# Transformer block with decayed linear attention and a gated feed-forward layer

A Trainium2 kernel in raw Bass, and a series of changes to it. Each change is traced through the code, then its result is given.

The kernel runs 16 groups of 256 tokens, each as two 128-token blocks, through layer norm, decayed linear attention, a gated output projection and a gated feed-forward layer. The tensor engine walks `RING`, a software pipeline in which one body works on steps of neighbouring groups and rotates them over three PSUM banks in `main`; scores, weight transposes and attention outputs use `sc_ps` and `o_ps`. The scalar engine evacuates PSUM, applies activations and writes fp16 high parts; the vector engine writes the low parts, norms, masks and state, and the sync engine loads and stores. Body -1 also prepares weights and row tables, and the down weights follow in body 0. Everything is ordered by hand-counted semaphores, most of which rise by a fixed number per group.

## The inputs

The reference program's inputs, by name, type and shape:

~~~text
L0_attn_x: float32 [4, 1024, 512]
L0_attn_slope_rate: float32 [16, 1, 1]
L0_attn_W_qkvu: float32 [2048, 512]
L0_attn_W_out: float32 [512, 512]
L0_ffn_gate_w: float32 [1408, 512]
L0_ffn_up_w: float32 [1408, 512]
L0_ffn_down_w: float32 [512, 1408]
L0_ffn_gate_s: float32 [1408]
L0_ffn_up_s: float32 [1408]
L0_ffn_down_s: float32 [512]
~~~

## The kernel

This version passes the check below. Parts that the changes do not touch are left out, as marked.

~~~python
from contextlib import ExitStack
import concourse.bass as bass
from concourse import mybir
F32 = mybir.dt.float32
F16 = mybir.dt.float16
I32 = mybir.dt.int32
ALU = mybir.AluOpType
ACT = mybir.ActivationFunctionType
AX_X = mybir.AxisListType.X
P = 128
B, T, D = 4, 1024, 512
H, DH = 16, 32
HPG = P // DH
HG = H // HPG
DC = D // P
FF = 1408
FC = FF // P
C = 128
NC = T // C
TB = 2
GT = TB * C
NG = B * T // GT
LN_EPS, RMS_EPS = 1e-5, 1e-6
X_UP = 2.0 ** 10
W_UP = 2.0 ** 14
XW_DOWN = 1.0 / (X_UP * W_UP)
TINY = 2.0 ** -30
EXPONENT = 0x7F800000
MAGNITUDE = 0x7FFFFFFF
RSQRT_SEED = float(0x5F3759DF)
C_IDENT, C_BLOCK, C_REV, C_KEEP = 0, P, 2 * P, 2 * P + 1
N_CONST = C_KEEP + NG
S_REL, S_MASK, S_POS, S_HEAD = (i * P for i in range(4))
N_SETUP = 4 * P
RAW_RING = 8
RING = [("kt", 0, 0), ("down", 0, -1), ("ln1", 0, 1), ("ln1", 1, 1), ("st", 0, 0), ("kt", 1, 0),
# ... lines 37 to 39 left out
PER = {"kt": 2, "down": 2, "st": 2, "ln1": 2, "ln2": 2, "q": 2, "k": 2, "ms": 1, "v": 2, "wo": 2, "u": 2, "gu": FC}
NBANK = 3
def build_program(nc, x, slope, w_qkvu, w_out, gate_w, up_w, down_w, gate_s, up_s, down_s, consts, setup_consts, out):
    with ExitStack() as ctx:
        def sb(name, shape, dt=F32):
            return ctx.enter_context(nc.sbuf_tensor(name, [P] + shape, dt))
        def sem(name):
            return ctx.enter_context(nc.semaphore(name))
# ... lines 48 to 125 left out
        main = [ctx.enter_context(nc.psum_tensor(f"main{i}", [P, 512], F32)) for i in range(NBANK)]
        sc_ps = [ctx.enter_context(nc.psum_tensor(f"scores{i}", [P, HG * C], F32)) for i in range(HPG)]
        o_ps = ctx.enter_context(nc.psum_tensor("o_ps", [P, HG * C], F32))
# ... lines 129 to 155 left out
        def present(i, off, kind="body"):
            return not isinstance(i, int) or 0 <= i + off < NG
        def val(kind, i, off, idx):
            return (i + off) * PER[kind] + idx + 1
# ... lines 160 to 178 left out
        SOURCES = {"q": (w_qkvu, wq_t, pw_q, 16, 4), "g": (gate_w, wg_t, pw_g, FC, 4), "u": (up_w, wu_t, pw_u, FC, 4),
                   "o": (w_out, wo_t, pw_o, DC, 4), "d": (down_w, wd_t, pw_d, DC, 1)}
        ORDER = (("q", 0), ("q", 4), ("q", 8), ("q", 12), ("g", 0), ("g", 4), ("o", 0), ("g", 8),
                 ("u", 0), ("u", 4), ("u", 8)) + tuple(("d", t) for t in range(DC))
        GROUPS = [(n,) + SOURCES[n][0:3] + (t0, min(SOURCES[n][4], SOURCES[n][3] - t0)) for n, t0 in ORDER]
        FIRST = {n: [g[0] for g in GROUPS].index(n) for n in "qguod"}
        TILES_BEFORE = [sum(g[5] for g in GROUPS[:gi]) for gi in range(len(GROUPS) + 1)]
        SETS = [(gi, t, b0, min(4, (FC if g[0] == "d" else DC) - b0)) for gi, g in enumerate(GROUPS)
                for t in range(g[5]) for b0 in range(0, FC if g[0] == "d" else DC, 4)]
        SETS_BEFORE = [sum(1 for s in SETS if s[0] < gi) for gi in range(len(GROUPS) + 1)]
        TABLES = (("v", DC), ("u", DC), ("o", DC), ("h", FC), ("d", DC))
        ROUNDS = {n: sum(-(-m // 4) for _, m in TABLES[:t + 1]) for t, (n, _) in enumerate(TABLES)}
        def sets_of(gi):
            return range(SETS_BEFORE[gi], SETS_BEFORE[gi + 1])
# ... lines 193 to 204 left out
        def is_body(i, n):
            return isinstance(i, int) and i == n
# ... lines 207 to 210 left out
        def _(sp):
            sp.dma_start(x_in[:], x_v[:, :, 0, :]).then_inc(x_loaded, 16)
            def load_tile(n):
                gi = max(g for g in range(len(GROUPS)) if TILES_BEFORE[g] <= n)
                row = (GROUPS[gi][4] + n - TILES_BEFORE[gi]) * P
                sp.dma_start(ring_raw[:, n % RAW_RING, :], GROUPS[gi][1][row:row + P, :]).then_inc(w_loaded[n % RAW_RING], 16)
            for n in range(4):
                load_tile(n)
            sp.dma_start(cst[:], consts).then_inc(c_loaded, 16)
            sp.dma_start(slope_row[0:1, :], slope.rearrange("h a b -> (a b) h")).then_inc(c_loaded, 16)
            sp.dma_start(slope_hg[0:HPG, :], slope.rearrange("(g j) a b -> j (g a b)", j=HPG),
                         allow_slow_non_contiguous=True).then_inc(c_loaded, 16)
            sp.dma_start(scst, setup_consts).then_inc(c_loaded, 16)
            for n in range(4, RAW_RING):
                load_tile(n)
            sp.dma_start(ffn_s[:, 0, :], gate_s.rearrange("(c p) -> p c", p=P),
                         allow_slow_non_contiguous=True).then_inc(small_loaded, 16)
            sp.dma_start(ffn_s[:, 1, :], up_s.rearrange("(c p) -> p c", p=P),
                         allow_slow_non_contiguous=True).then_inc(small_loaded, 16)
            sp.dma_start(down_sc[:], down_s.rearrange("(c p) -> p c", p=P),
                         allow_slow_non_contiguous=True).then_inc(small_loaded, 16)
            sp.dma_start(x_res[:], x_v[:, :, 0, :]).then_inc(res_loaded, 16)
            for n in range(RAW_RING, TILES_BEFORE[FIRST["d"]]):
                sp.wait_ge(p_pe, n - RAW_RING + 1)
                load_tile(n)
            def load_down(t):
                sp.dma_start(raw_tile(FIRST["d"] + t, 0), down_w[t * P:(t + 1) * P, :]).then_inc(wd_loaded[t], 16)
            def body(i):
                if is_body(i, 0):
                    sp.wait_ge(p_pe, SETS_BEFORE[FIRST["d"]])
                    sp.wait_ge(tables_done, 1)
                    load_down(0)
                    load_down(1)
                if present(i, 2):
                    sp.wait_ge(pe["ln1"], TB * (i + 1) + TB)
                    sp.dma_start(x_in[:], x_v[:, :, i + 2, :]).then_inc(x_loaded, 16)
                if present(i, -1):
                    sp.wait_ge(final, TB * (i - 1) + TB)
                    sp.dma_start(out_v[:, :, i - 1, :], x2[:]).then_inc(stored, 16)
                if is_body(i, 0):
                    sp.wait_ge(g_lo, 1)
                    load_down(2)
                    load_down(3)
                if present(i, 1) and not is_body(i, -1):
                    sp.wait_ge(pe["ln2"], TB * i + TB)
                    sp.dma_start(x_res[:], x_v[:, :, i + 1, :]).then_inc(res_loaded, 16)
            over(sp, body, 2)
            sp.wait_ge(stored, 16 * NG)
        @block.tensor
        def _(te):
# ... lines 261 to 263 left out
            nc.tensor.matmul(o_ps[:, H:H + HG], scst[0:HPG, S_HEAD:S_HEAD + P], slope_hg[0:HPG, :],
                             start=True, stop=True, skip_group_check=True).then_inc(s_pe, 1)
            rounds = [0]
            def row_table(src, cols, banks=(o_ps,)):
                for n, c0 in enumerate(range(0, cols, 4)):
                    if len(banks) == 1 and rounds[0]:
                        te.wait_ge(row_copied, rounds[0])
                    for c in range(min(4, cols - c0)):
                        last = nc.tensor.matmul(banks[n][:, c * P:(c + 1) * P],
                                                src[:, c0 + c:c0 + c + 1].to_broadcast([P, P]), ident,
                                                start=True, stop=True, skip_group_check=True)
                    last.then_inc(row_made, 1)
                    rounds[0] += 1
            def transpose_rows(gi):
                for n in sets_of(gi):
                    _, t, b0, nb = SETS[n]
                    te.wait_ge(p_scaled, TILES_BEFORE[gi] + t + 1)
                    if n >= HPG:
                        te.wait_ge(p_lo, n - HPG + 1)
                    if n == SETS_BEFORE[FIRST["d"]]:
                        te.wait_ge(probs_done, TB)
                    for b in range(nb):
                        last = nc.tensor.transpose(sc_ps[n % HPG][:, b * P:(b + 1) * P],
                                                   raw_tile(gi, t)[:, (b0 + b) * P:(b0 + b + 1) * P], ident)
                    last.then_inc(p_pe, 1)
            def setup_before(k, i):
                kind, idx = RING[k][0:2]
                if is_body(i, -1) and idx == 0 and kind in ("q", "k", "v", "u"):
# ... lines 292 to 294 left out
                    if kind == "v":
                        te.wait_ge(sc_ready, 3)
                        te.wait_ge(slopes_ready, 1)
                        row_table(sc_qk[:, 8:12], DC)
                    transpose_rows(g + 1)
                    if kind == "v":
                        te.wait_ge(p_inv, 4)
                        row_table(pw_q[:, 12:16], DC)
                    te.wait_ge(p_lo, SETS_BEFORE[g + 1])
                if is_body(i, 0):
                    if (kind, idx) == ("wo", 0):
                        transpose_rows(FIRST["d"])
                    if (kind, idx) == ("ln2", 0):
                        transpose_rows(FIRST["d"] + 1)
                    if (kind, idx) == ("gu", 4):
                        transpose_rows(FIRST["d"] + 2)
                    if (kind, idx) == ("gu", 8):
                        transpose_rows(FIRST["d"] + 3)
            TERMS = ((0, 0), (0, 1), (1, 0))
            def feature_major(ps, w, a, o0):
                for c in range(DC):
                    for n, (s, m) in enumerate(TERMS):
                        last = nc.tensor.matmul(ps, w[s][:, c, o0:o0 + P], a[m][:, c, :],
                                                start=(c == 0 and n == 0), stop=(c == DC - 1 and n == 2))
                return last
            def token_major(ps, a, b, w, o0, chunks):
                for c in range(chunks):
                    for n, (s, m) in enumerate(TERMS):
                        last = nc.tensor.matmul(ps, a[s][:, c, b * C:(b + 1) * C], w[m][:, c, o0:o0 + D],
                                                start=(c == 0 and n == 0), stop=(c == chunks - 1 and n == 2))
                return last
            def use(k, i):
                kind, idx, off = RING[k]
                if not present(i, off):
                    return
                setup_before(k, i)
                ps = main[k % NBANK]
                bank_free(te, k, i)
                tok = slice(idx * C, (idx + 1) * C)
                if kind == "kt":
                    te.wait_ge(freed["k"], val("k", i, 0, 1))
                    for g in range(HG):
                        last = nc.tensor.transpose(ps[:, g * P:(g + 1) * P], k_t[:, g, tok], ident)
                elif kind in ("ln1", "ln2"):
                    n = 0 if kind == "ln1" else 1
                    te.wait_ge(ln_done[n], TB * (i + off) + idx + 1)
                    for c in range(DC):
                        last = nc.tensor.transpose(ps[:, c * P:(c + 1) * P], (x_in, x_res)[n][:, idx, c * P:(c + 1) * P],
                                                   ident)
                elif kind == "down":
                    te.wait_ge(h_lo, (i - 1) * FC + FC)
                    last = token_major(ps[:], h_t, idx, wd_t, 0, FC)
                elif kind == "st":
                    te.wait_ge(freed["kt"], val("kt", i, 0, idx))
                    for g in range(HG):
                        last = nc.tensor.matmul(ps[:, g * P:(g + 1) * P], k_dec[:, g * P:(g + 1) * P],
                                                v[:, idx, g * P:(g + 1) * P], start=True, stop=True,
                                                skip_group_check=True)
                elif kind in ("q", "k", "u"):
                    te.wait_ge(freed["ln1"], val("ln1", i, 1, 1))
                    base = {"q": 0, "k": D, "u": 3 * D}[kind] + idx * 2 * P
                    for half in range(2):
                        last = feature_major(ps[:, half * GT:(half + 1) * GT], wq_t, xn_t, base + half * P)
                elif kind == "v":
                    te.wait_ge(freed["ln1"], val("ln1", i, 1, 1))
                    last = token_major(ps[:], xn_t, idx, wq_t, 2 * D, DC)
                elif kind == "ms":
                    te.wait_ge(o_sq_sum, i + 1)
                    nc.tensor.matmul(ps[:, 0:GT], ones[:], rms[:, 0, :], start=True, stop=True)
                    for b in range(TB):
                        last = nc.tensor.matmul(ps[:, GT + b:GT + b + 1], rms[:, 0, b * C:(b + 1) * C], ones[:, 0:1],
                                                start=True, stop=True, skip_group_check=True)
                elif kind == "wo":
                    te.wait_ge(g_lo, i + 1)
                    last = token_major(ps[:], g_t, idx, wo_t, 0, DC)
                elif kind == "gu":
                    te.wait_ge(freed["ln2"], val("ln2", i, 0, 1))
                    feature_major(ps[:, 0:GT], wg_t, g_t, idx * P)
                    last = feature_major(ps[:, GT:2 * GT], wu_t, g_t, idx * P)
                last.then_inc(pe[kind], 1)
            def scores(b, i):
                if not present(i, 0):
                    return
                te.wait_ge(freed["q"], val("q", i, 0, 1))
                if b > 0 or not (isinstance(i, int) and i == 0):
                    te.wait_ge(probs_done, TB * i + b)
                tok = slice(b * C, (b + 1) * C)
                for g in range(HG):
                    for j in range(HPG):
                        rows = slice(j * DH, (j + 1) * DH)
                        last = nc.tensor.matmul(sc_ps[j][:, g * C:(g + 1) * C], k_t[rows, g, tok], q_t[rows, g, tok],
                                                start=True, stop=True, skip_group_check=True)
                last.then_inc(pe_scores, 1)
            def outputs(b, i):
                if not present(i, 0):
                    return
                te.wait_ge(q_dec_done, TB * i + b + 1)
                te.wait_ge(probs_done, TB * i + b + 1)
                te.wait_ge(freed["v"], val("v", i, 0, 1))
                if not (isinstance(i, int) and i == 0):
                    te.wait_ge(st_done, TB * (i - 1) + b + 1)
                if b > 0 or not (isinstance(i, int) and i == 0):
                    te.wait_ge(o_read, TB * i + b)
                for g in range(HG):
                    nc.tensor.matmul(o_ps[:, g * C:(g + 1) * C], state[:, b, g, :], q_dec[:, g, :],
                                     start=(g == 0), stop=False, skip_group_check=True)
                for g in range(HG):
                    for j in range(HPG):
                        last = nc.tensor.matmul(o_ps[j * DH:(j + 1) * DH, g * C:(g + 1) * C],
                                                v[:, b, g * P + j * DH:g * P + (j + 1) * DH],
                                                probs[:, j, g * C:(g + 1) * C], start=False, stop=True,
                                                skip_group_check=True)
                last.then_inc(pe_o, 1)
            def body(i):
                for k, (kind, idx, off) in enumerate(RING):
                    if kind == "st":
                        outputs(idx, i)
                    use(k, i)
                    if kind == "kt":
                        scores(idx, i)
                    if k == 0 and is_body(i, 0):
                        te.wait_ge(row_copied, ROUNDS["h"])
                if is_body(i, -1):
                    for g in range(FIRST["g"] + 1, FIRST["d"]):
                        transpose_rows(g)
                        if g == FIRST["o"]:
                            te.wait_ge(p_inv, g + 1)
                            row_table(pw_o, DC)
                    te.wait_ge(sc_ready, 4)
                    te.wait_ge(row_copied, ROUNDS["o"])
                    te.wait_ge(freed["v"], TB)
                    te.wait_ge(freed["u"], 2)
                    row_table(h_unit, FC, (o_ps, main[1], main[2]))
                    te.wait_ge(p_lo, SETS_BEFORE[FIRST["d"]])
                if is_body(i, 0):
                    te.wait_ge(sc_ready, 5)
                    te.wait_ge(o_read, TB)
                    row_table(pw_d, DC)
                    te.wait_ge(row_copied, ROUNDS["d"])
                    te.wait_ge(p_lo, len(SETS))
            over(te, body)
        @block.scalar
        def _(act):
            def decay_tables(part):
                if part == 0:
                    act.wait_ge(slopes_ready, 1)
                for j in ((0, 1), (2, 3), ())[part]:
                    for g in range(HG):
                        h = g * HPG + j
                        nc.scalar.activation(decay[:, j, g, :], rel, ACT.Exp, scale=nslope[:, h:h + 1])
                if part == 2:
                    for g in range(HG):
                        nc.scalar.activation(q_decay[:, g, :], scst[:, S_POS:S_POS + P], ACT.Exp,
                                             scale=nslope[:, H + g:H + g + 1])
                    nc.scalar.activation(chunk_decay[:], nslope[:, H:H + HG], ACT.Exp, scale=float(C))
                    nc.scalar.activation(k_decay[:], nslope[:, 0:H], ACT.Exp,
                                         scale=cst[:, C_REV:C_REV + 1]).then_inc(act_tables, 1)
            rounds = [0]
            def copy_table(dst, cols, banks=(o_ps,), scale=1.0):
                for n, c0 in enumerate(range(0, cols, 4)):
                    m = min(4, cols - c0)
                    rounds[0] += 1
                    act.wait_ge(row_made, rounds[0])
                    nc.scalar.activation(dst[:, c0 * P:(c0 + m) * P], banks[n % len(banks)][:, 0:m * P], ACT.Copy,
                                         scale=scale).then_inc(row_copied, 1)
            def hi_parts(gi):
                _, _, dst, _, t0, _ = GROUPS[gi]
                for n in sets_of(gi):
                    _, t, b0, nb = SETS[n]
                    act.wait_ge(p_pe, n + 1)
                    o0 = (t0 + t) * P
                    nc.scalar.activation(dst[0][:, b0:b0 + nb, o0:o0 + P],
                                         sc_ps[n % HPG][:, 0:nb * P].rearrange("p (b o) -> p b o", b=nb),
                                         ACT.Copy, scale=W_UP).then_inc(p_hi, 1)
            def body(i):
                def product_silus(kind):
                    if not present(i, 1):
                        return
                    dst, base = (q_t, 0) if kind == "q" else (k_t, 4)
                    if is_body(i, -1):
                        if kind == "q":
                            hi_parts(0)
                        hi_parts(1 if kind == "q" else 2)
                        act.wait_ge(sc_ready, 1 if kind == "q" else 2)
                    for idx in range(2):
                        k = RING.index((kind, idx, 1))
                        act.wait_ge(pe[kind], val(kind, i, 1, idx))
                        if idx == 0 and not (isinstance(i, int) and i < 0):
                            act.wait_ge(pe_scores, TB * i + TB)
                            act.wait_ge(q_dec_done, TB * i + TB)
                        for half in range(2):
                            c = 2 * idx + half
                            last = nc.scalar.activation(dst[:, c, :], main[k % NBANK][:, half * GT:(half + 1) * GT],
                                                        ACT.Silu, scale=sc_qk[:, base + c:base + c + 1])
                        last.then_inc(freed[kind], 1)
                def output_out(b):
                    act.wait_ge(pe_o, TB * i + b + 1)
                    ops = o_ps[:].rearrange("p (g t) -> p g t", g=HG)
                    if b == 0 and not (isinstance(i, int) and i == 0):
                        act.wait_ge(g_lo, i)
                    nc.scalar.activation(o_t[:, :, b * C:(b + 1) * C], ops, ACT.Copy).then_inc(o_read, 1)
                if present(i, 1):
                    for t in range(TB):
                        act.wait_ge(pe["ln1"], val("ln1", i, 1, t))
                        if t == 0 and not (isinstance(i, int) and i < 0):
                            act.wait_ge(pe["u"], val("u", i, 0, 1))
                        k = RING.index(("ln1", t, 1))
                        nc.scalar.activation(xn_t[0][:, :, t * C:(t + 1) * C],
                                             main[k % NBANK][:].rearrange("p (c t) -> p c t", c=DC),
                                             ACT.Copy, scale=X_UP).then_inc(ln1_hi, 1)
                if present(i, 0):
                    output_out(0)
                product_silus("q")
                if present(i, 0):
                    output_out(1)
                    act.wait_ge(pe_o, TB * i + TB)
                    act.wait_ge(o_read, TB * i + TB)
                    nc.scalar.activation(o_sq, o_t, ACT.Square).then_inc(o_sq_done, 1)
                if present(i, 0):
                    act.wait_ge(g_done, i + 1)
                    if not (isinstance(i, int) and i == 0):
                        act.wait_ge(pe["gu"], val("gu", i, -1, FC - 1))
                    nc.scalar.activation(g_t[0][:], o_t, ACT.Copy).then_inc(g_hi, 1)
                product_silus("k")
                if is_body(i, 0):
                    hi_parts(FIRST["d"])
                if is_body(i, -1):
                    copy_table(v_row, DC)
                    hi_parts(3)
                    copy_table(u_row, DC)
                    hi_parts(4)
                def u_out(idx):
                    if not present(i, 1):
                        return
                    k = RING.index(("u", idx, 1))
                    act.wait_ge(pe["u"], val("u", i, 1, idx))
                    if idx == 0 and not (isinstance(i, int) and i < 0):
                        act.wait_ge(ou_done, i + 1)
                    nc.scalar.activation(u_t[:, 2 * idx:2 * idx + 2, :],
                                         main[k % NBANK][:].rearrange("p (h t) -> p h t", h=2),
                                         ACT.Copy, scale=XW_DOWN).then_inc(freed["u"], 1)
                u_out(0)
                if is_body(i, -1):
                    u_out(1)
                if is_body(i, -1):
                    for g in range(FIRST["g"] + 1, FIRST["d"]):
                        hi_parts(g)
                        if g == FIRST["o"]:
                            copy_table(o_row, DC, scale=1.0 / W_UP)
                        if g <= FIRST["g"] + 3:
                            decay_tables(g - FIRST["g"] - 1)
                    copy_table(h_row, FC, (o_ps, main[1], main[2]))
                if is_body(i, 0):
                    hi_parts(FIRST["d"] + 1)
                if present(i, 0):
                    for t in range(TB):
                        k = RING.index(("ln2", t, 0))
                        act.wait_ge(pe["ln2"], val("ln2", i, 0, t))
                        if t == 0:
                            act.wait_ge(pe["wo"], val("wo", i, 0, 1))
                        nc.scalar.activation(g_t[0][:, :, t * C:(t + 1) * C],
                                             main[k % NBANK][:].rearrange("p (c t) -> p c t", c=DC),
                                             ACT.Copy, scale=X_UP).then_inc(ln2_hi, 1)
                if not is_body(i, -1):
                    u_out(1)
                if present(i, 0):
                    if is_body(i, 0):
                        act.wait_ge(sc_ready, 4)
                    def hidden_hi(c):
                        act.wait_ge(h32_done, i * FC + c + 1)
# ... lines 565 to 581 left out
        def _(dve):
            ts, tt, stt = nc.vector.tensor_scalar, nc.vector.tensor_tensor, nc.vector.scalar_tensor_tensor
            count = [0]
            def link(ins):
                count[0] += 1
                ins.then_inc(s_chain, 1)
                dve.wait_ge(s_chain, count[0])
            nc.vector.memset(state[:], 0.0)
            link(nc.vector.memset(ones[:], 1.0))
            def lo_parts(gi):
                _, _, dst, _, t0, _ = GROUPS[gi]
                for n in sets_of(gi):
                    _, t, b0, nb = SETS[n]
                    o0 = (t0 + t) * P
                    dve.wait_ge(p_hi, n + 1)
                    stt(dst[1][:, b0:b0 + nb, o0:o0 + P],
                        sc_ps[n % HPG][:, 0:nb * P].rearrange("p (b o) -> p b o", b=nb), W_UP,
                        dst[0][:, b0:b0 + nb, o0:o0 + P], ALU.mult, ALU.subtract).then_inc(p_lo, 1)
            def power_of_two(dst, src, inv):
                link(ts(dst, src, TINY, None, ALU.max))
                link(ts(dst.bitcast(I32), dst.bitcast(I32), EXPONENT, None, ALU.bitwise_and))
                return nc.vector.reciprocal(inv, dst)
            def row_scales(gi):
                name, _, _, pw, t0, tiles = GROUPS[gi]
                for t in range(tiles):
                    if name in "od":
                        dve.wait_ge(p_mult, t0 + t + 1 + (DC if name == "d" else 0))
                    else:
                        raw_loaded(dve, gi, t)
                    last = nc.vector.tensor_reduce(small[:, 3, t:t + 1], raw_tile(gi, t), axis=AX_X, op=ALU.max,
                                                   apply_absolute_value=True)
                link(last)
                if gi >= 2:
                    dve.wait_ge(p_scaled, TILES_BEFORE[gi - 1])
                power_of_two(pw[:, t0:t0 + tiles], small[:, 3, 0:tiles], small[:, 4 + gi % 2, 0:tiles]).then_inc(p_inv, 1)
            def decay_tables():
                dve.wait_ge(s_pe, 1)
                ts(nslope[:], o_ps[:, 0:H + HG], -1.0, None, ALU.mult).then_inc(slopes_ready, 1)
            def decay_mask():
                dve.wait_ge(act_tables, 1)
                tt(decay[:].rearrange("p j g m -> p (j g) m"), decay[:].rearrange("p j g m -> p (j g) m"),
                   mask.unsqueeze(1).to_broadcast([P, H, C]), ALU.mult).then_inc(tables_done, 1)
            def qkv_scales(g):
                ts(sc_qk[:, 4 * g:4 * g + 4], pw_q[:, 4 * g:4 * g + 4], XW_DOWN, None, ALU.mult).then_inc(sc_ready, 1)
            def ffn_scales():
                dve.wait_ge(small_loaded, 48)
                for s in range(2):
                    link(ts(small[:, s, :].bitcast(I32), ffn_s[:, s, :].bitcast(I32), MAGNITUDE, None, ALU.bitwise_and))
                    link(power_of_two(small[:, s, :], small[:, s, :], small[:, 6 + s, :]))
                link(tt(small[:, 2, :], small[:, 0, :], small[:, 1, :], ALU.mult))
                link(tt(small[:, 2, :], small[:, 2, :], pw_g[:], ALU.mult))
                link(stt(h_unit[:], small[:, 2, :], 2.0 ** 7, pw_u[:], ALU.mult, ALU.mult))
                link(stt(sc_gate[:], pw_g[:], XW_DOWN, ffn_s[:, 0, :], ALU.mult, ALU.mult))
                link(nc.vector.reciprocal(small[:, 2, :], pw_g[:]))
                link(tt(small[:, 2, :], small[:, 2, :], small[:, 6, :], ALU.mult))
                link(tt(small[:, 2, :], small[:, 2, :], small[:, 7, :], ALU.mult))
                stt(sc_up[:], small[:, 2, :], XW_DOWN * 2.0 ** -7, ffn_s[:, 1, :], ALU.mult, ALU.mult).then_inc(sc_ready, 1)
            class Chain:
                def __init__(self, s, n, per):
                    self.s, self.n, self.per, self.k = s, n, per, 0
# ... lines 642 to 647 left out
            def rsqrt_guess(link, y, t, vv):
                link(ts(t.bitcast(I32), vv.bitcast(I32), 1, None, ALU.logical_shift_right))
                link(ts(y.bitcast(I32), t.bitcast(I32), -1.0, RSQRT_SEED, ALU.mult, ALU.add))
# ... lines 651 to 656 left out
            def layer_norm(which, src, dst, n, last):
                link = Chain(ln_chain[which], n, 14)
                st, m = stats[:, which], mv[:, which]
                link(last)
                nc.vector.memset(wait_slot[:], 0.0)
                for b in range(TB):
                    last = nc.vector.bn_aggr(m[:, b, :], st[:, b, :])
                link(last)
                vv, t, y = (ln_y[:, which, r, :] for r in range(3))
                link(ts(vv, m[:, :, 1], LN_EPS, None, ALU.add))
                rsqrt_guess(link, y, t, vv)
                rsqrt_steps(link, y, y, t, vv)
                link.end()
                for b in range(TB):
                    ts(dst[:, b, :], src[:, b, :], m[:, b, 0:1], y[:, b:b + 1],
                       ALU.subtract, ALU.mult).then_inc(ln_done[which], 1)
            def k_decayed(b, i):
                k = RING.index(("kt", b, 0))
                dve.wait_ge(pe["kt"], val("kt", i, 0, b))
                if b > 0 or not (isinstance(i, int) and i == 0):
                    dve.wait_ge(pe["st"], TB * i + b)
                tt(k_dec.rearrange("p (h d) -> p h d", h=H), main[k % NBANK][:].rearrange("p (h d) -> p h d", h=H),
                   k_decay[:].unsqueeze(2).to_broadcast([P, H, DH]), ALU.mult).then_inc(freed["kt"], 1)
            def q_decayed(b, i):
                dve.wait_ge(freed["q"], val("q", i, 0, 1))
                if b > 0 or not (isinstance(i, int) and i == 0):
                    dve.wait_ge(pe_o, TB * i + b)
                tt(q_dec, q_t[:, :, b * C:(b + 1) * C], q_decay[:], ALU.mult).then_inc(q_dec_done, 1)
            def weigh(b, i):
                dve.wait_ge(pe_scores, TB * i + b + 1)
                if not (isinstance(i, int) and i == 0) or b > 0:
                    dve.wait_ge(pe_o, TB * i + b)
                for j in range(HPG):
                    last = tt(probs[:, j, :], sc_ps[j][:], decay[:, j].rearrange("p g m -> p (g m)"), ALU.mult)
                last.then_inc(probs_done, 1)
            def new_state(b, i):
                k = RING.index(("st", b, 0))
                n = TB * i + b
                dve.wait_ge(pe["st"], n + 1)
                if b > 0:
                    dve.wait_ge(st_done, n)
                elif present(i, -1):
                    dve.wait_ge(final, TB * (i - 1) + 1)
                keep = cst[:, bass.ds(C_KEEP + i, 1)]
                stt(kv_new[:].rearrange("p (g e) -> p g e", g=HG), main[k % NBANK][:].rearrange("p (g e) -> p g e", g=HG),
                    keep, block_mask.unsqueeze(1).to_broadcast([P, HG, P]), ALU.mult, ALU.mult).then_inc(freed["st"], 1)
                stt(kv_old[:].rearrange("p (g e) -> p g e", g=HG), state[:, b], keep,
                    chunk_decay[:].unsqueeze(2).to_broadcast([P, HG, P]), ALU.mult, ALU.mult).then_inc(st_chain, 1)
                dve.wait_ge(st_chain, n + 1)
                tt(state[:, b].rearrange("p g e -> p (g e)"), kv_new[:], kv_old[:], ALU.add).then_inc(st_done, 1)
            def down_out(b, i):
                if not present(i, -1):
                    return
                k = RING.index(("down", b, -1))
                n = TB * (i - 1) + b
                dve.wait_ge(pe["down"], n + 1)
                if b == 0:
                    dve.wait_ge(res_added, TB * i)
                elif present(i, 0):
                    dve.wait_ge(st_done, TB * i + TB)
                else:
                    dve.wait_ge(final, n)
                tt(y_tmp[:], main[k % NBANK][:], d_row[:], ALU.mult).then_inc(freed["down"], 1)
            def down_added(b, i):
                if not present(i, -1):
                    return
                n = TB * (i - 1) + b
                dve.wait_ge(freed["down"], n + 1)
                tt(x2[:, b, :], x2[:, b, :], y_tmp[:], ALU.add).then_inc(final, 1)
            def token_parts(kind, dst, hi, i, off, t):
                k = RING.index((kind, t, off))
                dve.wait_ge(hi, val(kind, i, off, t))
                stt(dst[1][:, :, t * C:(t + 1) * C], main[k % NBANK][:].rearrange("p (c t) -> p c t", c=DC), X_UP,
                    dst[0][:, :, t * C:(t + 1) * C], ALU.mult, ALU.subtract).then_inc(freed[kind], 1)
            def v_out(idx, i):
                if not present(i, 1):
                    return
                k = RING.index(("v", idx, 1))
                dve.wait_ge(pe["v"], val("v", i, 1, idx))
                if idx == 0 and not (isinstance(i, int) and i < 0):
                    dve.wait_ge(pe["st"], TB * i + TB)
                if is_body(i, -1):
                    dve.wait_ge(row_copied, ROUNDS["v"])
                tt(v[:, idx, :], main[k % NBANK][:], v_row[:], ALU.mult).then_inc(freed["v"], 1)
            def body(i):
                if present(i, 0):
                    k_decayed(0, i)
                    q_decayed(0, i)
                if present(i, 1):
                    dve.wait_ge(x_loaded, 16 * (i + 1) + 16)
                    for b in range(TB):
                        last = nc.vector.bn_stats(stats[:, 0, b, :], x_in[:, b, :])
                    layer_norm(0, x_in, x_in, i + 1, last)
                if present(i, 0):
                    weigh(0, i)
# ... lines 752 to 757 left out
                        token_parts("ln1", xn_t, ln1_hi, i, 1, t)
                if present(i, 0):
                    new_state(0, i)
                    k_decayed(1, i)
                    q_decayed(1, i)
                    weigh(1, i)
                if is_body(i, -1):
                    decay_tables()
                    row_scales(1)
                    qkv_scales(0)
                    lo_parts(0)
                    row_scales(2)
                    qkv_scales(1)
                    lo_parts(1)
                    row_scales(3)
                    qkv_scales(2)
                    lo_parts(2)
                    row_scales(4)
                    lo_parts(3)
                if present(i, 0):
                    new_state(1, i)
                    dve.wait_ge(o_sq_done, i + 1)
                    nc.vector.tensor_reduce(rms[:, 0, :], o_sq.rearrange("p h t -> p t h"), axis=AX_X,
                                            op=ALU.add).then_inc(o_sq_sum, 1)
                    dve.wait_ge(freed["u"], val("u", i, 0, 1))
                    dve.wait_ge(o_read, TB * i + TB)
                    tt(o_t, o_t, u_t, ALU.mult).then_inc(ou_done, 1)
                    if is_body(i, 0):
                        row_scales(FIRST["d"])
                    step = Chain(g_chain, i, 2)
                    dve.wait_ge(pe["ms"], i + 1)
                    k = RING.index(("ms", 0, 0))
                    ts(rms[:, 1, :], main[k % NBANK][:, 0:GT], 1.0 / D, RMS_EPS, ALU.mult, ALU.add)
                    ts(rms_tok[:, 0, :], main[k % NBANK][:, GT:GT + TB], 1.0 / D, RMS_EPS,
                       ALU.mult, ALU.add).then_inc(freed["ms"], 1)
                    dve.wait_ge(freed["ms"], i + 1)
                    rsqrt_guess(step, rms[:, 3, :], rms[:, 2, :], rms[:, 1, :])
                    step.end()
                down_out(1, i)
                if present(i, 0):
                    dve.wait_ge(ou_done, i + 1)
                    tt(o_t, o_t, rms[:, 3, :].unsqueeze(1).to_broadcast([P, HG, GT]), ALU.mult).then_inc(g_done, 1)
                down_added(1, i)
                if present(i, 0):
                    dve.wait_ge(g_hi, i + 1)
                    tt(g_t[1][:], o_t, g_t[0][:], ALU.subtract).then_inc(g_lo, 1)
                    step = Chain(rms_chain, i, 13)
                    vv, t, y, y0, f = (rms_tok[:, r, :] for r in range(5))
                    rsqrt_guess(step, y0, t, vv)
                    rsqrt_steps(step, y, y0, t, vv)
                    step(nc.vector.reciprocal(y0, y0))
                    step(tt(f, y, y0, ALU.mult))
# ... lines 810 to 816 left out
                    for b in range(TB):
                        k = RING.index(("wo", b, 0))
                        dve.wait_ge(pe["wo"], val("wo", i, 0, b))
                        if b == 0 and present(i, -1):
                            dve.wait_ge(final, TB * (i - 1) + TB)
                        elif b == 0:
                            dve.wait_ge(st_done, TB * i + TB)
                        else:
                            dve.wait_ge(res_added, TB * i + b)
                        tt(y_tmp[:], main[k % NBANK][:], o_row[:], ALU.mult).then_inc(freed["wo"], 1)
                        dve.wait_ge(freed["wo"], val("wo", i, 0, b))
                        stt(x2[:, b, :], y_tmp[:], f[:, b:b + 1], x_res[:, b, :], ALU.mult, ALU.add).then_inc(res_added, 1)
                        dve.wait_ge(res_added, TB * i + b + 1)
                        last = nc.vector.bn_stats(stats[:, 1, b, :], x2[:, b, :])
                    layer_norm(1, x2, x_res, i, last)
                for idx in range(TB):
                    v_out(idx, i)
                if is_body(i, -1):
                    for g in range(FIRST["g"] + 1, FIRST["d"]):
                        row_scales(g)
                        lo_parts(g - 1)
                    ffn_scales()
                    lo_parts(FIRST["d"] - 1)
                    decay_mask()
                    dve.wait_ge(row_copied, ROUNDS["o"])
                if is_body(i, 0):
                    lo_parts(FIRST["d"] + 1)
                if present(i, 0):
                    for t in range(TB):
                        token_parts("ln2", g_t, ln2_hi, i, 0, t)
                    def hidden_lo(c):
                        dve.wait_ge(h_hi, i * FC + c + 1)
                        tt(h_t[1][:, c, :], h32[:, c % 2, :], h_t[0][:, c, :], ALU.subtract).then_inc(h_lo, 1)
                    for c in range(FC):
                        k = RING.index(("gu", c, 0))
                        dve.wait_ge(silu_done, i * FC + c + 1)
                        if c >= 2 or not is_body(i, 0):
                            dve.wait_ge(h_lo, i * FC + max(c - 1, 0))
                        stt(h32[:, c % 2, :], main[k % NBANK][:, GT:2 * GT], sc_up[:, c:c + 1],
                            silu_g[:, c % 2, :], ALU.mult, ALU.mult).then_inc(h32_done, 1)
# ... lines 857 to 889 left out
NAMES = {"L0_attn_x": "x", "L0_attn_slope_rate": "slope", "L0_attn_W_qkvu": "w_qkvu", "L0_attn_W_out": "w_out",
         "L0_ffn_gate_w": "gate_w", "L0_ffn_up_w": "up_w", "L0_ffn_down_w": "down_w",
         "L0_ffn_gate_s": "gate_s", "L0_ffn_up_s": "up_s", "L0_ffn_down_s": "down_s"}
def kernel(**inputs):
# ... lines 894 to 913 left out
    aps = {n: nc.dram_tensor(n, a.shape, mybir.dt.from_np(a.dtype), kind="ExternalInput").ap()
           for n, a in arrays.items()}
    out = nc.dram_tensor("out", (B, T, D), F32, kind="ExternalOutput").ap()
# ... lines 917 to 921 left out
~~~

## The check

Each version is built for the chip and then run in the instruction-level simulator with its race detector on. The run must end, and the outputs must be finite and agree with the reference within bounds. A version can fail by a data race (a PSUM bank conflict among them), a semaphore race, a deadlock, NaN or inf, wrong values, a read of memory that it has not written, or a refusal by the build. The simulator fills memory that was never written with NaN and refuses most reads of bytes that still belong to an earlier tile.

## Change 1, to the kernel above

~~~diff
--- before.py
+++ after.py
@@ -248,7 +248,7 @@
                     sp.wait_ge(final, TB * (i - 1) + TB)
                     sp.dma_start(out_v[:, :, i - 1, :], x2[:]).then_inc(stored, 16)
                 if is_body(i, 0):
-                    sp.wait_ge(g_lo, 1)
+                    sp.wait_ge(g_lo, TB)
                     load_down(2)
                     load_down(3)
                 if present(i, 1) and not is_body(i, -1):
@@ -333,8 +333,19 @@
                 tok = slice(idx * C, (idx + 1) * C)
                 if kind == "kt":
                     te.wait_ge(freed["k"], val("k", i, 0, 1))
+                    te.wait_ge(freed["q"], val("q", i, 0, 1))
+                    if idx > 0 or not is_body(i, 0):
+                        te.wait_ge(probs_done, TB * i + idx)
                     for g in range(HG):
                         last = nc.tensor.transpose(ps[:, g * P:(g + 1) * P], k_t[:, g, tok], ident)
+                        if g == HG - 1:
+                            last.then_inc(pe["kt"], 1)
+                        for j in range(HPG):
+                            rows = slice(j * DH, (j + 1) * DH)
+                            last = nc.tensor.matmul(sc_ps[j][:, g * C:(g + 1) * C], k_t[rows, g, tok],
+                                                    q_t[rows, g, tok], start=True, stop=True, skip_group_check=True)
+                    last.then_inc(pe_scores, 1)
+                    return
                 elif kind in ("ln1", "ln2"):
                     n = 0 if kind == "ln1" else 1
                     te.wait_ge(ln_done[n], TB * (i + off) + idx + 1)
@@ -365,26 +376,13 @@
                         last = nc.tensor.matmul(ps[:, GT + b:GT + b + 1], rms[:, 0, b * C:(b + 1) * C], ones[:, 0:1],
                                                 start=True, stop=True, skip_group_check=True)
                 elif kind == "wo":
-                    te.wait_ge(g_lo, i + 1)
+                    te.wait_ge(g_lo, TB * i + idx + 1)
                     last = token_major(ps[:], g_t, idx, wo_t, 0, DC)
                 elif kind == "gu":
                     te.wait_ge(freed["ln2"], val("ln2", i, 0, 1))
                     feature_major(ps[:, 0:GT], wg_t, g_t, idx * P)
                     last = feature_major(ps[:, GT:2 * GT], wu_t, g_t, idx * P)
                 last.then_inc(pe[kind], 1)
-            def scores(b, i):
-                if not present(i, 0):
-                    return
-                te.wait_ge(freed["q"], val("q", i, 0, 1))
-                if b > 0 or not (isinstance(i, int) and i == 0):
-                    te.wait_ge(probs_done, TB * i + b)
-                tok = slice(b * C, (b + 1) * C)
-                for g in range(HG):
-                    for j in range(HPG):
-                        rows = slice(j * DH, (j + 1) * DH)
-                        last = nc.tensor.matmul(sc_ps[j][:, g * C:(g + 1) * C], k_t[rows, g, tok], q_t[rows, g, tok],
-                                                start=True, stop=True, skip_group_check=True)
-                last.then_inc(pe_scores, 1)
             def outputs(b, i):
                 if not present(i, 0):
                     return
@@ -410,8 +408,6 @@
                     if kind == "st":
                         outputs(idx, i)
                     use(k, i)
-                    if kind == "kt":
-                        scores(idx, i)
                     if k == 0 and is_body(i, 0):
                         te.wait_ge(row_copied, ROUNDS["h"])
                 if is_body(i, -1):
@@ -491,7 +487,7 @@
                     act.wait_ge(pe_o, TB * i + b + 1)
                     ops = o_ps[:].rearrange("p (g t) -> p g t", g=HG)
                     if b == 0 and not (isinstance(i, int) and i == 0):
-                        act.wait_ge(g_lo, i)
+                        act.wait_ge(g_lo, TB * i)
                     nc.scalar.activation(o_t[:, :, b * C:(b + 1) * C], ops, ACT.Copy).then_inc(o_read, 1)
                 if present(i, 1):
                     for t in range(TB):
@@ -511,10 +507,12 @@
                     act.wait_ge(o_read, TB * i + TB)
                     nc.scalar.activation(o_sq, o_t, ACT.Square).then_inc(o_sq_done, 1)
                 if present(i, 0):
-                    act.wait_ge(g_done, i + 1)
-                    if not (isinstance(i, int) and i == 0):
-                        act.wait_ge(pe["gu"], val("gu", i, -1, FC - 1))
-                    nc.scalar.activation(g_t[0][:], o_t, ACT.Copy).then_inc(g_hi, 1)
+                    for b in range(TB):
+                        tok = slice(b * C, (b + 1) * C)
+                        act.wait_ge(g_done, TB * i + b + 1)
+                        if b == 0 and not (isinstance(i, int) and i == 0):
+                            act.wait_ge(pe["gu"], val("gu", i, -1, FC - 1))
+                        nc.scalar.activation(g_t[0][:, :, tok], o_t[:, :, tok], ACT.Copy).then_inc(g_hi, 1)
                 product_silus("k")
                 if is_body(i, 0):
                     hi_parts(FIRST["d"])
@@ -796,11 +794,16 @@
                 down_out(1, i)
                 if present(i, 0):
                     dve.wait_ge(ou_done, i + 1)
-                    tt(o_t, o_t, rms[:, 3, :].unsqueeze(1).to_broadcast([P, HG, GT]), ALU.mult).then_inc(g_done, 1)
+                    for b in range(TB):
+                        tok = slice(b * C, (b + 1) * C)
+                        tt(o_t[:, :, tok], o_t[:, :, tok], rms[:, 3, tok].unsqueeze(1).to_broadcast([P, HG, C]),
+                           ALU.mult).then_inc(g_done, 1)
                 down_added(1, i)
                 if present(i, 0):
-                    dve.wait_ge(g_hi, i + 1)
-                    tt(g_t[1][:], o_t, g_t[0][:], ALU.subtract).then_inc(g_lo, 1)
+                    for b in range(TB):
+                        tok = slice(b * C, (b + 1) * C)
+                        dve.wait_ge(g_hi, TB * i + b + 1)
+                        tt(g_t[1][:, :, tok], o_t[:, :, tok], g_t[0][:, :, tok], ALU.subtract).then_inc(g_lo, 1)
                     step = Chain(rms_chain, i, 13)
                     vv, t, y, y0, f = (rms_tok[:, r, :] for r in range(5))
                     rsqrt_guess(step, y0, t, vv)
~~~

The change folds `scores` into the "kt" step, interleaving its matmuls with the transposes, and splits the `g_done`, `g_hi` and `g_lo` work into one increment per token block. Two things are to be checked: whether the "kt" step's added waits on `freed["q"]` and `probs_done` can always be met, and whether every wait on `g_done`, `g_hi` and `g_lo` matches the new counts.

`product_silus("q")` stands ahead of `product_silus("k")` on the scalar queue, and in body i - 1 each brings its semaphore to 2i + 2. The "kt" step already awaited that count of `freed["k"]`, and ScalarE is a strict FIFO by the Trainium skill's TensorE page, so `freed["q"]` is there too. For `probs_done`, `outputs(0, i)` at "st" 0 awaits 2i + 1 ahead of "kt" 1, and `outputs(1, i - 1)` awaits 2i ahead of the next body's "kt" 0. Group 0's first step is exempt. Neither wait can park the queue, and `pe["kt"]` still rises once, on the fourth transpose.

`g_done`, `g_hi` and `g_lo` now rise twice per group. The scalar copies and the vector subtractions await `TB * i + b + 1`. "wo" awaits `TB * i + idx + 1`, which covers the 128 columns `token_major` reads. `output_out(0)` awaits 2i, all of the earlier groups, and the sync engine awaits 2, all of group 0. Both `g_done` increments precede the first `g_hi` wait, so no circle forms.

Verdict: it passes the check.

Result: the version passed the check.

## Change 2, to the kernel above

~~~diff
--- before.py
+++ after.py
@@ -248,7 +248,7 @@
                     sp.wait_ge(final, TB * (i - 1) + TB)
                     sp.dma_start(out_v[:, :, i - 1, :], x2[:]).then_inc(stored, 16)
                 if is_body(i, 0):
-                    sp.wait_ge(g_lo, 1)
+                    sp.wait_ge(g_lo, TB)
                     load_down(2)
                     load_down(3)
                 if present(i, 1) and not is_body(i, -1):
~~~

The change raises the count of `g_lo` that the sync engine awaits in body 0 before `load_down(2)` and `load_down(3)` from 1 to `TB`. Two things are to be checked: whether `g_lo` reaches `TB` without needing work that depends on those loads, and whether the later transposes of `FIRST["d"] + 2` and `FIRST["d"] + 3` in body 0 can still get their tiles.

`g_lo` rises once per group, on the subtraction that fills `g_t[1]`. The vector engine's body 0 makes it 1, and only its body 1 makes it 2. That body opens with `k_decayed(0, 1)`, which awaits `pe["kt"]` at `val("kt", 1, 0, 0)` = 3. Body 0 of the tensor engine supplies two, and the third belongs to its first step of body 1. The sync engine therefore stays at `sp.wait_ge(g_lo, TB)` until the tensor engine has left body 0.

Ahead of "gu" 4 in body 0, the tensor engine calls `transpose_rows(FIRST["d"] + 2)`. The groups before the down weights hold 16 + 11 + 4 + 11 = 42 tiles and two down tiles follow, so it awaits `p_scaled` at 45. The tile that count announces is row block 2 of `down_w`, which `load_down(2)` brings, and that load is behind the sync engine's wait.

The circle is closed: the sync engine needs the vector engine's body 1, that needs the tensor engine's body 1, and the tensor engine needs the tile. "gu" 8 and the fourth down tile are never reached.

Verdict: it deadlocks.

Result: the version deadlocked.

~~~text
DeadlockException: Deadlock detected!
simulate(): machine quiescent with 20 timeline(s) still parked — deadlock:
  core 0 I-1175: parked on SemWait { wait: SyncWait { sync_type: semaphore, id: 173, ant_name: Some("p_scaled"), wait_mode: sem_ge_imm, wait_value: Some(45), wait_reg: None }, receive_overhead_ns: 12 }
  core 0 I-146: parked on SemWait { wait: SyncWait { sync_type: semaphore, id: 138, ant_name: Some("g_lo"), wait_mode: sem_ge_imm, wait_value: Some(2), wait_reg: None }, receive_overhead_ns: 0 }
  core 0 I-2951: parked on SemWait { wait: SyncWait { sync_type: semaphore, id: 150, ant_name: Some("h32_done"), wait_mode: sem_ge_imm, wait_value: Some(3), wait_reg: None }, receive_overhead_ns: 8 }
[cut]
~~~

## Change 3, on top of change 1

~~~diff
--- before.py
+++ after.py
@@ -487,7 +487,7 @@
                     act.wait_ge(pe_o, TB * i + b + 1)
                     ops = o_ps[:].rearrange("p (g t) -> p g t", g=HG)
                     if b == 0 and not (isinstance(i, int) and i == 0):
-                        act.wait_ge(g_lo, TB * i)
+                        act.wait_ge(g_lo, i)
                     nc.scalar.activation(o_t[:, :, b * C:(b + 1) * C], ops, ACT.Copy).then_inc(o_read, 1)
                 if present(i, 1):
                     for t in range(TB):
~~~

The change lowers the value of `g_lo` that `output_out(0)` awaits from `TB * i` to `i`. Two things are to be checked: whether the `pe_o` wait implies, through the previous group's "wo" steps, that all its reads of `o_t` are done before `output_out(0)` writes, and whether the second block of `o_t` is likewise free when `output_out(1)` writes it.

`output_out(0)` first awaits `pe_o` at 2i + 1. That increment sits on the last matmul of `outputs(0, i)`, issued at "st" 0 of the tensor engine's body i. All of body i - 1 is ahead of it on that queue, including "wo" 1 of group i - 1, which awaits `g_lo` at 2(i - 1) + 1 + 1 = 2i. The `g_lo` increments sit on the vector subtractions that read `o_t`, one for each block. Each of those awaited `g_hi`, raised by the scalar copy that read the same block. The square stands before those copies on the scalar queue, and the vector multiplies of `o_t` end in the `g_done` that the copies await. So at `pe_o` = 2i + 1 all readers of both blocks of group i - 1 are finished, whatever smaller count of `g_lo` is named beside it. The value i is below 2i, so the lowered wait passes at once and can park nothing.

`output_out(1)` writes columns 128 to 255 of `o_t` after `pe_o` reaches 2i + 2, later on the same scalar queue. The 2i counted by "wo" 1 includes the second block's subtraction, so these columns are also free. For group 0 no reader from an earlier group exists, and the wait is not emitted.

Verdict: it passes the check.

Result: the version passed the check.
